# Two attention layers with routed expert blocks on one token stream

A Trainium2 kernel in raw Bass, and a series of changes to it. Each change is traced through the code, then its result is given.

Each layer's attention runs as eight groups of four heads, with PE, ACT, DVE, the pool engine and SP each following its own instruction stream and meeting only on semaphores. While PE makes group G's transposed scores and value products, it also fills a two-slot PSUM ring with score tiles of group G + 1, from which DVE takes row maxima and counts `ring_free`. ACT exponentiates the scores, copies bank 7 into `Osb` and issues a DMA of the softmax sums to `sums`; DVE inverts them, SP writes them back into `Osb`, and an "R" ring unit spreads them so that DVE can write the normalised result to `OT`. `ring_plan` fixes at which step each ring unit stands, and SP's `feed` reloads the double-buffered stacks and bias behind counts of PE's progress.

## The inputs

The reference program's inputs, by name, type and shape:

~~~text
L0_attn_x: float32 [2, 1024, 128]
L0_attn_Wq: float32 [128, 128]
L0_attn_bq: float32 [128]
L0_attn_Wk: float32 [128, 128]
L0_attn_bk: float32 [128]
L0_attn_Wv: float32 [128, 128]
L0_attn_bv: float32 [128]
L0_attn_Wp: float32 [128, 128]
L0_attn_bp: float32 [128]
L0_attn_bias_table: float32 [249, 16]
L0_attn_temperature: float32 [1]
L0_ffn_router_w: float32 [8, 128]
L0_ffn_expert_bias: float32 [8]
L0_ffn_w1: float32 [8, 256, 128]
L0_ffn_w3: float32 [8, 256, 128]
L0_ffn_w2: float32 [8, 128, 256]
L0_ffn_sw1: float32 [2, 256, 128]
L0_ffn_sw3: float32 [2, 256, 128]
L0_ffn_sw2: float32 [2, 128, 256]
L1_attn_W_Q: float32 [128, 128]
L1_attn_W_K: float32 [128, 128]
L1_attn_W_V: float32 [128, 128]
L1_attn_W_O: float32 [128, 128]
L1_ffn_ln1_w: float32 [128]
L1_ffn_ln1_b: float32 [128]
L1_ffn_ln2_w: float32 [128]
L1_ffn_ln2_b: float32 [128]
L1_ffn_smha_sim: float32 [128, 8]
L1_ffn_smha_gates: float32 [8]
L1_ffn_q_proj: float32 [8, 128, 128]
L1_ffn_k_proj: float32 [8, 128, 128]
L1_ffn_v_proj: float32 [8, 128, 128]
L1_ffn_o_proj: float32 [8, 128, 128]
L1_ffn_moe_sim: float32 [128, 8]
L1_ffn_moe_gates: float32 [8]
L1_ffn_w1: float32 [8, 128, 128]
L1_ffn_w2: float32 [8, 128, 128]
~~~

## The kernel

This version passes the check below. Parts that the changes do not touch are left out, as marked.

~~~python
import math
from contextlib import ExitStack
import concourse.bass as bass
from concourse import mybir
F32 = mybir.dt.float32
BF16 = mybir.dt.bfloat16
ALU = mybir.AluOpType
ACT = mybir.ActivationFunctionType
AX = mybir.AxisListType
P = 128
C = 128
BATCH, SEQ = 2, 1024
TOK = BATCH * SEQ
NT = TOK // P
NC = TOK // 512
HEADS, HD = 16, 8
HG = 4
NG = HEADS // HG
GROUPS = BATCH * NG
KT = SEQ // P
PARTS = 3
STACK = PARTS * PARTS * HD
HID = 256
EXP = 8
FFN_SEQ = EXP + 2
REL = 249
DREV = 384
NEG = -1.0e30
LN_EPS = 1e-5
class Chain:
    def __init__(self, eng, sem):
        self.eng, self.sem, self.n, self.term = eng, sem, 0, 0
    def link(self, ins):
        self.n += 1
        ins.then_inc(self.sem, 1)
        self.eng.wait_ge(self.sem, self.term + self.n)
    def enter(self, it, per):
        self.start, self.per, self.term = self.n, per, it * per
    def leave(self, iters):
        assert self.n - self.start == self.per, (self.n - self.start, self.per)
        self.n, self.term = self.start + self.per * iters, 0
def t_steps(layer):
    if layer == 0:
        return [(h, k, 0) for h in range(2) for k in range(KT)]
    return [(h, k, max(0, k - 4 * h) * P) for h in range(2) for k in range(4 * h + 4)]
def s_units(layer):
    order = list(range(2, KT)) + [0, 1]
    return [(j, q, SEQ if layer == 0 else (q + 1) * P) for q in order for j in range(HG)]
def ring_plan(layer, carry, s_phase, t_phase):
    steps = t_steps(layer)
    n = len(steps)
    plan = [[] for _ in range(n)]
    first_of_half1 = next(i for i, s in enumerate(steps) if s[0] == 1)
    if carry:
        plan[3].append(("Q", 1))
        plan[5].append(("R", 1))
    if t_phase:
        plan[first_of_half1 + 3].append(("Q", 0))
        plan[first_of_half1 + 5].append(("R", 0))
    if s_phase:
        units = s_units(layer)
        span = n - 2 if t_phase else n
        total, done, at = sum(u[2] for u in units), 0, 0
        for u in units:
            while at < span - 1 and done >= total * (at + 1) / span:
                at += 1
            plan[at].append(("S", u))
            done += u[2]
        plan[span if t_phase else span - 1].append(("M",))
    return plan
def block_net(nc, a, out):
    ctx = ExitStack()
    with ctx:
        def sb(name, shape, dt=F32):
            return ctx.enter_context(nc.sbuf_tensor(name, shape, dt))
        def sem(name):
            return ctx.enter_context(nc.semaphore(name))
        def dram(name, shape, dt):
            return nc.dram_tensor(name, shape, dt).ap()
# ... lines 80 to 83 left out
        PS = ctx.enter_context(nc.psum_tensor("PS", [P, 8 * 512], F32))
        def bank(n, lo=0, hi=512):
            return PS[:, n * 512 + lo:n * 512 + hi]
# ... lines 87 to 116 left out
        def at(kib, size):
            return arena[:, kib * 256:(kib + size) * 256]
        def bf(kib, size):
            return at(kib, size).bitcast(BF16)
        stack = {n: bf(k, 16).rearrange("p (s j t) -> p s j t", s=2, j=HG)
                 for n, k in (("Sq", 0), ("Sk", 16), ("Tq", 32), ("Tk", 48))}
        V = at(64, 8).rearrange("p (g k c) -> p g k c", g=GROUPS, k=KT)
# ... lines 124 to 127 left out
        OT = at(100, 32).rearrange("p (g q) -> p g q", g=GROUPS)
# ... lines 129 to 157 left out
        PT = at(128, 16).rearrange("p (k q) -> p k q", k=KT)
# ... lines 159 to 164 left out
        temp, qscale = cols[:, 7:8], cols[:, 8:9]
        x_in = [sem(f"x_in{c}") for c in range(NC)]
        w_in, fw_in, tbl_in = sem("w_in"), sem("fw_in"), sem("tbl_in")
        zero_done, const_done = sem("zero_done"), sem("const_done")
# ... lines 169 to 172 left out
        tr_ps, tr_ev = sem("tr_ps"), sem("tr_ev")
        q_ps, k_ps, v_ps = sem("q_ps"), sem("k_ps"), sem("v_ps")
        q_ev, k_ev, v_ev = sem("q_ev"), sem("k_ev"), sem("v_ev")
        hi_done, rest_done, mid_done, split_done = sem("hi_done"), sem("rest_done"), sem("mid_done"), sem("split_done")
        qk_stored = [sem(f"qk_stored{l}") for l in range(2)]
        drev_ready, drev_stored = sem("drev_ready"), sem("drev_stored")
        lg_ps, gx_ready, ge_ready, comb_ready, cb_ps, cb_ev = (sem(n) for n in (
            "lg_ps", "gx_ready", "ge_ready", "comb_ready", "cb_ps", "cb_ev"))
        comb_stored = sem("comb_stored")
        sq_ready, gate_exp, gneg = sem("sq_ready"), sem("gate_exp"), sem("gneg")
        f_w = [sem(f"f_w{s}") for s in range(2)]
        f_c = [sem(f"f_c{s}") for s in range(2)]
        h_ps, a_made, g_made, y_done, y_ev = (sem(n) for n in ("h_ps", "a_made", "g_made", "y_done", "y_ev"))
        att = [{n: sem(f"{n}{l}") for n in (
            "ones_set", "s_ld0", "s_ld1", "t_ld0", "t_ld1", "h_ld0", "h_ld1", "m_ld",
            "ring_full", "ring_free", "st_ps", "e_done", "av_done", "o_ev", "m_ready", "v_staged", "sum_in0", "sum_in1", "sum_inv", "rrow_in", "pj_ps", "pj_ev")}
            for l in range(2)]
        rw_in, rw2_in = sem("rw_in"), sem("rw2_in")
        x_made, x_used, x_ev, vt_ps, vt_ev = (sem(n) for n in ("x_made", "x_used", "x_ev", "vt_ps", "vt_ev"))
        s1_ps, s1_max, s1_exp, s1_p, pt_ps, pt_ev, o1_ps, o1_ev = (sem(n) for n in (
            "s1_ps", "s1_max", "s1_exp", "s1_p", "pt_ps", "pt_ev", "o1_ps", "o1_ev"))
        ox_made, ox_used, hs_ev = sem("ox_made"), sem("ox_used"), sem("hs_ev")
        i_ps, i_gelu, i_g, i_used, moe_ps, moe_ev = (sem(n) for n in ("i_ps", "i_gelu", "i_g", "i_used", "moe_ps", "moe_ev"))
        fin_silu, fin_x, fin_ps, fin_ev, stored = (sem(n) for n in ("fin_silu", "fin_x", "fin_ps", "fin_ev", "stored"))
        W_LOADS = 28
        NS = [len(t_steps(l)) for l in range(2)]
        UNITS = len(s_units(0)) + 1
        def ring_base(G):
            return UNITS if isinstance(G, int) and G == 0 else (G - 1) * (UNITS + 2) + (2 * UNITS + 1)
        def ring_after_s(G):
            return UNITS if isinstance(G, int) and G == 0 else (G - 1) * (UNITS + 2) + (2 * UNITS + 1)
        def groups(eng, body, chain=None, per=0):
            body(0, 0, False, True)
            with eng.Fori(0, 3) as it:
                if chain:
                    chain.enter(it, per)
                body(it * 2 + 1, 1, True, True)
                body(it * 2 + 2, 0, True, True)
            if chain:
                chain.leave(3)
            body(GROUPS - 1, 1, True, False)
        block = ctx.enter_context(nc.Block())
        @block.sync
        def _(sp):
# ... lines 217 to 221 left out
            for l in range(2):
# ... lines 223 to 226 left out
                for j in range(HG):
                    sp.dma_start(wo[32 * j:32 * j + HD, l, :, :], w_v[j]).then_inc(w_in, 16)
                    n += 1
            for k, name in enumerate(("router_T", "L1_ffn_smha_sim", "L1_ffn_moe_sim")):
# ... lines 231 to 246 left out
            def store_qk(l):
                for which, sp32, dr, order in ((0, qsp, q_dram[l], (0, 1, 2, 0, 1)), (1, ksp, k_dram[l], (0, 1, 2))):
                    sp.wait_ge(split_done, 2 * l + which + 1)
                    for n_, part in enumerate(order):
                        for b in range(BATCH):
                            dst = dr[b * NG:(b + 1) * NG, :, n_, :, :].rearrange("g j d t -> (g j) d t")
                            sp.dma_start(dst, sp32[:, part, b * SEQ:(b + 1) * SEQ]).then_inc(qk_stored[l], 16)
            def load_stack(l, which, G, parity):
                ld = att[l][f"{which.lower()}_ld{parity}"]
                for j in range(HG):
                    for name, dr, np_, step in (("q", q_dram[l], PARTS + 2, 1), ("k", k_dram[l], PARTS, 0)):
                        src = bass.AP(tensor=dr.tensor, offset=G * (HG * np_ * HD * SEQ) + j * np_ * HD * SEQ,
                                      ap=[[step * HD * SEQ, PARTS], [SEQ, PARTS * HD], [1, SEQ]])
                        sp.dma_start(stack[which + name][0:STACK, parity, j, :], src).then_inc(ld, 16)
            def load_bias(G, parity):
                for j in range(HG):
                    src = bass.AP(tensor=drev_dram.tensor, offset=G * (HG * PARTS * DREV) + j * PARTS * DREV,
                                  ap=[[1, P], [DREV, PARTS], [1, 256]])
                    sp.dma_start(Hst[:, parity, j, :, :], src).then_inc(att[0][f"h_ld{parity}"], 16)
            def load_max(l, G, parity):
                A = att[l]
                sp.wait_ge(A["m_ready"], G + 1)
                for part in range(PARTS):
                    dst = stack["Tq"][STACK + part:STACK + part + 1, parity, :, :].rearrange("p j (q t) -> p (j q) t", t=P)
                    sp.dma_start(dst, mrow[:, part, :]).then_inc(A["m_ld"], 16)
            def attention_loads(l):
                A = att[l]
                sp.wait_ge(A["ones_set"], 1)
                sp.wait_ge(qk_stored[l], 16 * 16)
                if l == 0:
                    sp.wait_ge(drev_stored, 16 * PARTS * BATCH)
                load_stack(l, "S", 0, 0)
                if l == 0:
                    load_bias(0, 0)
                load_stack(l, "T", 0, 0)
                load_stack(l, "S", 1, 1)
                if l == 0:
                    load_bias(1, 1)
                load_stack(l, "T", 1, 1)
            def attention_feed(l):
                A = att[l]
                NSJ = NS[l] * HG
                def sums_back(G, half):
                    sp.wait_ge(A["sum_inv"], G * 2 + (half + 1))
                    sp.dma_start(Osb[HD:P:32, half, :].rearrange("j (c e) -> j c e", e=16), rsums[:, half, :]).then_inc(A["rrow_in"], 16)
                def feed(G, parity, first, s_next, t_next):
                    load_max(l, G, parity)
                    if l == 0 and not first and t_next:
                        sp.wait_ge(A["st_ps"], G * NSJ)
                        load_bias(G + 1, 1 - parity)
                    if not first:
                        sums_back(G - 1, 1)
                    if l == 1 and not first and t_next:
                        sp.wait_ge(A["st_ps"], G * NSJ)
                    if s_next:
                        sp.wait_ge(A["ring_full"], ring_after_s(G))
                        load_stack(l, "S", G + 2, parity)
                    if not first and t_next:
                        load_stack(l, "T", G + 1, 1 - parity)
                    sums_back(G, 0)
                feed(0, 0, True, True, False)
                with sp.Fori(0, 2) as it:
                    feed(it * 2 + 1, 1, False, True, True)
                    feed(it * 2 + 2, 0, False, True, True)
                feed(5, 1, False, True, True)
                feed(6, 0, False, False, True)
                feed(7, 1, False, False, False)
                sums_back(GROUPS - 1, 1)
            store_qk(0)
            sp.wait_ge(drev_ready, 1)
# ... lines 317 to 322 left out
            sp.wait_ge(comb_stored, 16)
            sp.wait_ge(qk_stored[0], 16 * 16)
            comb_rows = comb_dram[0].rearrange("(e t) k -> e (t k)", e=EXP)
            def load_gate(e, slot):
                sp.dma_start(cwb[:, slot, :], comb_rows[e].partition_broadcast(P)).then_inc(f_c[slot], 16)
            load_gate(0, 1)
            def next_expert(n, slot, routed):
                sp.wait_ge(y_done, n * 8 + 8)
                sp.dma_start(fw0[:, slot, 0:768], a["ffn_w"][n + 2]).then_inc(f_w[slot], 16)
                if routed:
                    load_gate(n + 1, slot)
# ... lines 334 to 339 left out
            attention_feed(0)
            sp.wait_ge(y_ev, NC)
            for n_, name in enumerate(("q_proj", "k_proj", "v_proj", "o_proj", "w1", "w2")):
                sp.dma_start(fw[:, n_ * 1024:(n_ + 1) * 1024].rearrange("p (e c) -> p e c", e=EXP),
# ... lines 344 to 349 left out
            sp.wait_ge(comb_stored, 32)
            sp.wait_ge(att[1]["pj_ev"], NC)
            rows = comb_dram[1].rearrange("(e t) k -> e (t k)", e=EXP)
            for e in range(EXP):
# ... lines 354 to 361 left out
            for c in range(NC):
                sp.wait_ge(fin_ev, c + 1)
                sp.dma_start(o_v[:, 4 * c:4 * c + 4, :], otok[:, 4 * c:4 * c + 4, :]).then_inc(stored, 16)
            sp.wait_ge(stored, 16 * NC)
        @block.gpsimd
        def _(pool):
# ... lines 368 to 387 left out
            def attention(l):
                A = att[l]
                if l == 0:
                    pool.wait_ge(split_done, 2)
                    pool.wait_ge(cb_ev, 1)
                else:
                    pool.wait_ge(cb_ev, 2)
                pool.wait_ge(v_ev, 4 * (l + 1))
                own.link(g.memset(Vst[:, :, :, :, :], 0.0))
                own.link(g.memset(Vst[:, :, :, :, HD:HD + 1], 1.0))
                g.memset(stack["Tk"][64:96, :, :, :], 1.0).then_inc(A["ones_set"], 1)
                pool.wait_ge(A["ones_set"], 1)
                def stage(G, parity):
                    src = V[:, G, :, :].rearrange("p k (j c) -> p k j c", j=HG)
                    g.tensor_copy(Vst[:, parity, :, :, 0:HD], src).then_inc(A["v_staged"], 1)
                def body(G, parity, carry, s_phase):
                    if s_phase:
                        if carry:
                            pool.wait_ge(A["av_done"], G * NS[l])
                        stage(G + 1, 1 - parity)
                stage(0, 0)
                groups(pool, body)
            attention(0)
            attention(1)
        @block.scalar
        def _(act):
            s = nc.scalar
            def copies(first, dst, count_from):
                for c in range(NC):
                    act.wait_ge(tr_ps, count_from + c + 1)
                    s.activation(dst(c), bank(first + c), ACT.Copy).then_inc(tr_ev, 1)
            def split_hi(l):
                for n, (src, dst) in enumerate(((q32, qsp), (k32, ksp))):
                    act.wait_ge(q_ev if n == 0 else k_ev, 4 * (l + 1))
                    s.activation(dst[:, 0, :], src, ACT.Copy).then_inc(hi_done, 1)
                for n, (src, dst) in enumerate(((q32, qsp), (k32, ksp))):
                    act.wait_ge(rest_done, 2 * l + n + 1)
                    s.activation(dst[:, 1, :], src, ACT.Copy).then_inc(mid_done, 1)
            def gate_exps(n):
                act.wait_ge(gx_ready, n)
                s.activation(gated[:, :, :], gated[:, :, :], ACT.Exp).then_inc(ge_ready, 1)
            def attention(l):
                A = att[l]
                steps = t_steps(l)
                n_exp = len(steps) * HG
                def evac(G, half):
                    if half == 0:
                        act.wait_ge(A["av_done"], G * len(steps) + sum(1 for x in steps if x[0] == 0))
                    else:
                        act.wait_ge(A["av_done"], (G + 1) * len(steps))
                    s.activation(Osb[:, half, :], bank(7), ACT.Copy).then_inc(A["o_ev"], 1)
                    act.wait_ge(A["o_ev"], G * 2 + (half + 1))
                    act.dma_start(sums[:, half, :], Osb[HD:P:32, half, :].rearrange("j (c e) -> j c e", e=16)).then_inc(A[f"sum_in{half}"], 16)
                def body(G, parity, carry, s_phase):
                    first_of_half1 = next(i for i, x in enumerate(steps) if x[0] == 1)
                    for i, (h, kt, off) in enumerate(steps):
                        for j in range(HG):
                            m = HG * i + j
                            act.wait_ge(A["st_ps"], G * n_exp + m + 1)
                            if i >= 2:
                                act.wait_ge(A["av_done"], G * len(steps) + i - 1)
                            elif carry:
                                act.wait_ge(A["av_done"], G * len(steps) + i - 1)
                            w = 512 - off
                            s.activation(Pr[:, m % 8, 0:w], bank(4 + m % 3, 0, w), ACT.Exp).then_inc(A["e_done"], 1)
                        if i == 0 and carry:
                            act.wait_ge(A["ring_free"], ring_base(G))
                            evac(G - 1, 1)
                        if i == first_of_half1:
                            if carry:
                                act.wait_ge(A["ring_free"], ring_base(G))
                            evac(G, 0)
                groups(act, body)
                act.wait_ge(A["ring_free"], ring_base(GROUPS - 1) + 2)
                evac(GROUPS - 1, 1)
            def root_var(n):
                act.wait_ge(var_ready, n)
                s.activation(small[:, 2, :], small[:, 1, :], ACT.Sqrt).then_inc(rstd_ready, 1)
            def root_squares(n):
                act.wait_ge(ss_ready, n)
                s.activation(gl[:, n, 128:152], gl[:, n, 128:152], ACT.Sqrt).then_inc(norm_ready, 1)
# ... lines 469 to 479 left out
            def silu_units(n_term, base):
                for u in range(8):
                    act.wait_ge(h_ps, n_term + base + u + 1)
                    if not (isinstance(n_term, int) and base + u < 2):
                        act.wait_ge(g_made, n_term + base + u - 1)
                    s.activation(fa[:, u % 2, :], bank(2 * (u % 2)), ACT.Silu).then_inc(a_made, 1)
# ... lines 486 to 491 left out
            for c in range(NC):
                s.activation(n1T[:, 512 * c:512 * (c + 1)], bank(4 + c), ACT.Silu).then_inc(y_ev, 1)
            attention(0)
            copies(4, lambda c: xtok[:, 4 * c:4 * c + 4, :].rearrange("p t c -> p (t c)"), 8)
# ... lines 496 to 510 left out
            for c in range(NC):
                act.wait_ge(att[1]["pj_ps"], c + 1)
                if c == 0:
                    act.wait_ge(att[1]["v_staged"], GROUPS)
                s.activation(sT1[:, 512 * c:512 * (c + 1)], bank(c), ACT.Copy).then_inc(att[1]["pj_ev"], 1)
            with act.Fori(0, BATCH) as b:
                act.wait_ge(x_used, b * EXP + EXP)
# ... lines 518 to 521 left out
                for qt in range(KT):
# ... lines 523 to 528 left out
                    if qt in (4, 7):
                        half = 0 if qt == 4 else 1
                        act.wait_ge(o1_ps, b * 2 + half + 1)
                        s.activation(attnT[:, bass.ds(b * SEQ + 512 * half, 512)], bank(6 + half), ACT.Copy).then_inc(o1_ev, 1)
            copies(4, lambda c: xtok[:, 4 * c:4 * c + 4, :].rearrange("p t c -> p (t c)"), 20)
            root_var(4)
# ... lines 535 to 552 left out
        def _(dve):
# ... lines 554 to 575 left out
            def split_rest(l):
                for n, (src, dst) in enumerate(((q32, qsp), (k32, ksp))):
                    dve.wait_ge(hi_done, 2 * l + n + 1)
                    v.tensor_tensor(src, src, dst[:, 0, :], ALU.subtract).then_inc(rest_done, 1)
                for n, (src, dst) in enumerate(((q32, qsp), (k32, ksp))):
                    dve.wait_ge(mid_done, 2 * l + n + 1)
                    v.tensor_tensor(dst[:, 2, :], src, dst[:, 1, :], ALU.subtract).then_inc(split_done, 1)
            def per_token(x):
                return x.unsqueeze(2).to_broadcast([P, NT, EXP])
            def per_expert(x):
                return x.unsqueeze(1).to_broadcast([P, NT, EXP])
# ... lines 587 to 615 left out
            def gate_logits(n):
                dve.wait_ge(lg_ps, n + 1)
                v.tensor_copy(gl[:, n, 0:152], bank(4, 0, 152)).then_inc(ss_ready, 1)
                dve.wait_ge(norm_ready, n)
                own.link(v.tensor_scalar(gl[:, n, 128:152], gl[:, n, 128:152], 1e-12, None, ALU.max))
                own.link(v.reciprocal(gl[:, n, 128:152], gl[:, n, 128:152]))
                raw = gl[:, n, 0:128].rearrange("p (t e) -> p t e", e=EXP)
                own.link(v.tensor_tensor(lg[:, :, :], raw, per_token(gl[:, n, 128:144]), ALU.mult))
                own.link(v.tensor_tensor(lg[:, :, :], lg[:, :, :], per_expert(gl[:, n, 144:152]), ALU.mult))
                own.link(v.tensor_tensor(lg[:, :, :], lg[:, :, :], per_expert(erow[:, n, :]), ALU.subtract))
            def attention(l):
                A = att[l]
                def unit(U, parity, what):
                    dve.wait_ge(A["ring_full"], U + 1)
                    lo = 1024 * parity
                    if what[0] == "S":
                        j, q, w = what[1]
                        v.reduce_max(mx[:, j * KT + q:j * KT + q + 1], PS[:, lo:lo + w], axis=AX.X).then_inc(A["ring_free"], 1)
                    elif what[0] == "R":
                        G, half = what[1]
                        dst = OT[:, G, 512 * half:512 * (half + 1)]
                        v.tensor_tensor(dst, Osb[:, half, :], PS[:, lo:lo + 512], ALU.mult).then_inc(A["ring_free"], 1)
                    else:
                        G = what[1]
                        n = HG * KT
                        src = PS[0:n, lo:lo + P]
                        if not (isinstance(G, int) and G == 0):
                            dve.wait_ge(A["m_ld"], G * 48)
                        own.link(v.tensor_scalar(mrow[:, 0, :], src, -1.0, None, ALU.mult))
                        v.scalar_tensor_tensor(mres[:, :], src, -1.0, mrow[:, 0, :], ALU.mult, ALU.subtract).then_inc(A["ring_free"], 1)
                        dve.wait_ge(A["ring_free"], U + 1)
                        own.link(v.tensor_copy(mrow[:, 1, :], mres[:, :]))
                        v.tensor_tensor(mrow[:, 2, :], mres[:, :], mrow[:, 1, :], ALU.subtract).then_inc(A["m_ready"], 1)
                def invert(G, half):
                    dve.wait_ge(A[f"sum_in{half}"], G * 16 + 16)
                    v.reciprocal(rsums[:, half, :], sums[:, half, :]).then_inc(A["sum_inv"], 1)
                def units(G, U, parity, plan):
                    n = 0
                    for step in plan:
                        for what in step:
                            if what[0] == "Q":
                                invert(G - 1 if what[1] else G, what[1])
                                continue
                            if what[0] == "R":
                                what = ("R", (G - 1 if what[1] else G, what[1]))
                            if what[0] == "M":
                                what = ("M", G + 1)
                            unit(U + n, (parity + n) % 2, what)
                            n += 1
                def body(G, parity, carry, s_phase):
                    base = ring_base(G)
                    base_parity = ring_base(2 - parity if carry else 0) % 2
                    units(G, base, base_parity, ring_plan(l, carry, s_phase, True))
                units(-1, 0, 0, ring_plan(l, False, True, False))
                groups(dve, body, own, 4)
                invert(GROUPS - 1, 1)
                last = ring_base(GROUPS - 1) + 2
                unit(last, last % 2, ("R", (GROUPS - 1, 1)))
            def x_ready(c):
                dve.wait_ge(x_in[c], 16)
            layer_norm(1, xtok, ztok, x_ready)
            dve.wait_ge(w_in, 16 * (W_LOADS + 1))
            own.link(v.tensor_scalar(qscale, temp, 0.1, 10.0, ALU.max, ALU.min))
            own.link(v.tensor_scalar(qscale, qscale, math.sqrt(C), None, ALU.mult))
            own.link(v.reciprocal(qscale, qscale))
            for c in range(NC):
                dve.wait_ge(q_ps, c + 1)
                v.tensor_scalar(q32[:, 512 * c:512 * (c + 1)], bank(4 + c), bq, qscale, ALU.add, ALU.mult).then_inc(q_ev, 1)
            def values(l, first):
                for c in range(NC):
                    dve.wait_ge(v_ps, 4 * l + c + 1)
                    b, k0 = c // 2, 4 * (c % 2)
                    dst = V[:, b * NG:(b + 1) * NG, k0:k0 + 4, :].rearrange("p g k c -> p k g c")
                    src = bank(first + c).rearrange("p (k g c) -> p k g c", k=4, g=NG)
                    if l == 0:
                        bias = bvb[:, :].rearrange("p (g c) -> p g c", g=NG).unsqueeze(1).to_broadcast([P, 4, NG, 32])
                        v.tensor_tensor(dst, src, bias, ALU.add).then_inc(v_ev, 1)
                    else:
                        v.tensor_copy(dst, src).then_inc(v_ev, 1)
            values(0, 4)
# ... lines 696 to 713 left out
            def ffn_units(n_term, base, slot, routed):
                for u in range(8):
                    U = base + u
# ... lines 717 to 735 left out
            for c in range(NC):
                dve.wait_ge(att[0]["pj_ps"], c + 1)
                part = slice(512 * c, 512 * (c + 1))
                dve.wait_ge(y_ev, c + 1)
                own.link(v.scalar_tensor_tensor(n1T[:, part], bank(c), bp, n1T[:, part], ALU.add, ALU.mult))
                v.tensor_tensor(xT[:, part], xT[:, part], n1T[:, part], ALU.add).then_inc(att[0]["pj_ev"], 1)
            layer_norm(2, xtok, ztok, lambda c: dve.wait_ge(tr_ev, 8 + c + 1))
            dve.wait_ge(z_ready, 8)
            layer_norm(3, ztok, zz)
            for c in range(NC):
                dve.wait_ge(q_ps, 4 + c + 1)
                v.tensor_scalar(q32[:, 512 * c:512 * (c + 1)], bank(c), 1.0 / math.sqrt(HD), None, ALU.mult).then_inc(q_ev, 1)
            values(1, 0)
            split_rest(1)
            gate_logits(1)
            gate(1)
            attention(1)
            dve.wait_ge(att[1]["pj_ev"], NC)
            dve.wait_ge(rw_in, 16 * EXP)
            with dve.Fori(0, BATCH) as b:
# ... lines 756 to 815 left out
        def _(pe):
            def mm(out_, lhsT, rhs, start=True, stop=True):
                return nc.tensor.matmul(out_, lhsT, rhs, start=start, stop=stop)
            def transposes(src, first, ready):
                for c in range(NC):
                    ready(c)
                    for k in range(4):
                        ins = nc.tensor.transpose(bank(first + c, P * k, P * (k + 1)), src(4 * c + k), ident[:, :])
                    ins.then_inc(tr_ps, 1)
            def project(l, w, first, done, ready):
                for c in range(NC):
                    ready(c)
                    mm(bank(first + c), w[:, l, :], xnT[:, 512 * c:512 * (c + 1)]).then_inc(done, 1)
            def project_v(l, first, ready):
                for c in range(NC):
                    ready(c)
                    for k in range(4):
                        t = 4 * c + k
                        ins = mm(bank(first + c, P * k, P * (k + 1)), xnT[:, t * P:(t + 1) * P], wv[:, l, :])
                    ins.then_inc(v_ps, 1)
            def comb_T(n, b_):
                pe.wait_ge(comb_ready, n + 1)
                nc.tensor.transpose(bank(b_, 0, P), comb[:, :, :].rearrange("p e t -> p (e t)"), ident[:, :]).then_inc(cb_ps, 1)
            def gate_products(n, srcT):
                pe.wait_ge(sq_ready, n)
                pe.wait_ge(gneg, 1)
                sq = zz.rearrange("p t c -> p (t c)")
                for t in range(NT):
                    mm(bank(4, 8 * t, 8 * t + 8), srcT[:, t * P:(t + 1) * P], router[:, n, :])
                    mm(bank(4, 128 + t, 129 + t), sq[:, t * P:(t + 1) * P], ones[:, 0:1])
                mm(bank(4, 144, 152), ones[:, :], simsq[:, n - 1, :]).then_inc(lg_ps, 1)
            def attention(l):
                A = att[l]
# ... lines 849 to 851 left out
                def s_unit(U, parity, j, q, w, slot):
                    lo = 1024 * parity
                    queries = stack["Sq"][0:STACK, slot, j, q * P:(q + 1) * P]
                    for k0 in range(0, w, 512):
                        k1 = min(w, k0 + 512)
                        extra = []
                        if l == 0 and q < 2 and k0 == 512:
                            h0 = 256 if q == 0 else 384
                            extra = [(h0, flip[:, :], Hst[:, slot, j, part, 0:512 - h0]) for part in range(PARTS)]
                        if l == 1 and k1 == w:
                            extra = [(k1 - k0 - P, identb[:, :], mask_qk[:, :])]
                        ins = mm(PS[:, lo + k0:lo + k1], queries, stack["Sk"][0:STACK, slot, j, k0:k1], stop=not extra)
                        for n, (c0, lhsT, rhs) in enumerate(extra):
                            ins = mm(PS[:, lo + k0 + c0:lo + k1], lhsT, rhs, start=False, stop=n == len(extra) - 1)
                    ins.then_inc(A["ring_full"], 1)
                def unit(U, parity, what, slot):
                    if not (isinstance(U, int) and U < 2):
                        pe.wait_ge(A["ring_free"], U - 1)
                    if what[0] == "S":
                        s_unit(U, parity, *what[1], slot)
                    elif what[0] == "R":
                        G, half = what[1]
                        pe.wait_ge(A["rrow_in"], G * 32 + 16 * half + 16)
                        mm(PS[:, 1024 * parity:1024 * parity + 512], sel[:, :], Osb[:, half, :]).then_inc(A["ring_full"], 1)
                    else:
                        pe.wait_ge(A["ring_free"], U)
                        nc.tensor.transpose(PS[0:HG * KT, 1024 * parity:1024 * parity + P], mx[:, :], ident[:, :])\
                            .then_inc(A["ring_full"], 1)
                def st_step(G, i, parity, carry, heads):
                    h, kt, off = steps[i]
                    for j in heads:
                        m = HG * i + j
                        if m >= 3:
                            pe.wait_ge(A["e_done"], G * n_st + m - 2)
                        elif carry:
                            pe.wait_ge(A["e_done"], G * n_st)
                        w = 512 - off
                        q0 = 512 * h + off
                        dst = bank(4 + m % 3, 0, w)
                        extra = []
                        if l == 0 and h == 0 and kt == KT - 2:
                            extra = [(0, Hst[:, parity, j, part, 0:P], flip[:, :]) for part in range(PARTS)]
                        if l == 0 and h == 0 and kt == KT - 1:
                            extra = [(q * P, Hst[:, parity, j, part, P * (1 - q):P * (2 - q)], flip[:, :])
                                     for q in range(2) for part in range(PARTS)]
                        if l == 1 and kt * P == q0:
                            extra = [(0, identb[:, :], mask_kq[:, :])]
                        ins = mm(dst, stack["Tk"][0:STACK + PARTS, parity, j, kt * P:(kt + 1) * P],
                                 stack["Tq"][0:STACK + PARTS, parity, j, q0:q0 + w], stop=not extra)
                        for n, (c0, lhsT, rhs) in enumerate(extra):
                            ins = mm(bank(4 + m % 3, c0, c0 + P), lhsT, rhs, start=False, stop=n == len(extra) - 1)
                        ins.then_inc(A["st_ps"], 1)
                def av_step(G, i, parity):
                    h, kt, off = steps[i]
                    pe.wait_ge(A["e_done"], G * n_st + HG * (i + 1))
                    if i == 0:
                        pe.wait_ge(A["v_staged"], G + 1)
                        if not (isinstance(G, int) and G == 0):
                            pe.wait_ge(A["o_ev"], G * 2)
                    if i == half0:
                        pe.wait_ge(A["o_ev"], G * 2 + 1)
                    last = i + 1 == len(steps) or steps[i + 1][0] != h
                    for j in range(HG):
                        ins = mm(PS[32 * j:32 * (j + 1), 7 * 512 + off:8 * 512], Vst[:, parity, kt, j, :],
                                 Pr[:, (HG * i + j) % 8, 0:512 - off], start=kt == 0, stop=last)
                    ins.then_inc(A["av_done"], 1)
                def body(G, parity, carry, s_phase):
                    plan = ring_plan(l, carry, s_phase, True)
                    U = 0
                    base = ring_base(G)
                    base_parity = ring_base(2 - parity if carry else 0) % 2
                    for i in range(len(steps)):
                        if i == 0:
                            wait_loads("t", G, parity)
                            pe.wait_ge(A["m_ld"], G * 48 + 48)
                            if s_phase:
                                wait_loads("s", G + 1, 1 - parity)
                                if l == 0:
                                    wait_bias(G + 1, 1 - parity)
                        todo = [w for w in plan[i] if w[0] != "Q"]
                        for j in range(HG):
                            st_step(G, i, parity, carry, (j,))
                            if j == 1:
                                if i == 0 and carry:
                                    av_step(G - 1, len(steps) - 1, 1 - parity)
                                if i > 0:
                                    av_step(G, i - 1, parity)
                            now = len(todo) if j == HG - 1 else 0 if j == 1 and len(todo) < 3 else 1
                            for what in todo[:now]:
                                if what[0] == "R":
                                    what = ("R", (G - 1 if what[1] else G, what[1]))
                                unit(base + U, (base_parity + U) % 2, what, 1 - parity)
                                U += 1
                            todo = todo[now:]
                def wait_loads(which, G, parity):
                    pe.wait_ge(A[f"{which}_ld{parity}"], (G - parity) * 64 + 128)
                def wait_bias(G, parity):
                    pe.wait_ge(A[f"h_ld{parity}"], (G - parity) * 32 + 64)
# ... lines 950 to 952 left out
                U = 0
# ... lines 954 to 960 left out
                unit(last, last % 2, ("R", (GROUPS - 1, 1)), 0)
                pe.wait_ge(A["ring_free"], last + 1)
                for c in range(NC):
                    for g in range(NG):
                        ins = mm(bank(c), wo[:, l, g, :], OT[:, (c // 2) * NG + g, 512 * (c % 2):512 * (c % 2 + 1)],
                                 start=g == 0, stop=g == NG - 1)
                    ins.then_inc(A["pj_ps"], 1)
            pe.wait_ge(const_done, 1)
            transposes(lambda t: xtok[:, t, :], 4, lambda c: pe.wait_ge(x_in[c], 16))
# ... lines 970 to 979 left out
            def up(n_term, U, u, slot, ready):
                if u == 0:
                    pe.wait_ge(f_w[slot], ready)
                if not (isinstance(n_term, int) and U < 2):
                    pe.wait_ge(g_made, n_term + U - 1)
                x = xnT[:, 512 * (u // 2):512 * (u // 2 + 1)]
                w0 = 128 * (u % 2)
                mm(bank(2 * (u % 2)), fw0[:, slot, w0:w0 + 128], x)
                mm(bank(2 * (u % 2) + 1), fw0[:, slot, 256 + w0:256 + w0 + 128], x).then_inc(h_ps, 1)
            def down(n_term, U, u, slot, first, last):
                pe.wait_ge(g_made, n_term + U + 1)
                w0 = 512 + 128 * (u % 2)
                mm(bank(4 + u // 2), fw0[:, slot, w0:w0 + 128], fg[:, u % 4, :], start=first and u % 2 == 0,
                   stop=last and u % 2 == 1).then_inc(y_done, 1)
            def expert(n_term, base, slot, ready, first=False, last=False, carry=False, flush=True):
                for u in range(8):
                    if u >= 2:
# ... lines 997 to 1010 left out
            expert(0, 72, 1, 16 * 5, last=True)
            pe.wait_ge(y_ev, NC)
            attention(0)
            transposes(lambda t: xT[:, t * P:(t + 1) * P], 4, lambda c: pe.wait_ge(att[0]["pj_ev"], c + 1))
            transposes(lambda t: ztok[:, t, :], 0, lambda c: pe.wait_ge(z_ready, 4 + c + 1))
            transposes(lambda t: zz[:, t, :], 4, lambda c: pe.wait_ge(z_ready, 8 + c + 1))
# ... lines 1017 to 1025 left out
            pe.wait_ge(fw_in, 16 * 6)
            pe.wait_ge(att[1]["pj_ev"], NC)
            with pe.Fori(0, BATCH) as b:
                for e in range(EXP):
# ... lines 1030 to 1050 left out
                def p_transposes(qt):
                    pe.wait_ge(s1_p, b * KT + qt + 1)
                    if qt:
                        pe.wait_ge(pt_ev, b * KT + qt)
                    for k in range(qt + 1):
                        ins = nc.tensor.transpose(PS[:, 2048 + k * P:2048 + (k + 1) * P], P1[:, qt % 2, k * P:(k + 1) * P], ident[:, :])
                    ins.then_inc(pt_ps, 1)
                def values(half):
                    pe.wait_ge(pt_ev, b * KT + 4 * half + 4)
                    for kt in range(4 * half + 4):
                        off = max(0, kt - 4 * half) * P
                        ins = mm(bank(6 + half, off, 512), vtok[:, kt, :], PT[:, kt, off:512], start=kt == 0, stop=kt == 4 * half + 3)
                    ins.then_inc(o1_ps, 1)
# ... lines 1064 to 1083 left out
            with pe.Fori(0, BATCH) as b:
                for u in range(2 * EXP + 2):
                    if u < 2 * EXP:
                        e, c = u // 2, u % 2
                        if u >= 4:
                            pe.wait_ge(i_gelu, b * 16 + u - 3)
                        mm(bank(u % 4), fw1[:, e, :], xnT[:, bass.ds(b * SEQ + 512 * c, 512)]).then_inc(i_ps, 1)
                    if u >= 2:
                        e, c = (u - 2) // 2, u % 2
                        pe.wait_ge(i_g, b * 16 + u - 1)
                        mm(bank(4 + c), fw2[:, e, :], gg[:, (u - 2) % 4, :], start=e == 0, stop=e == EXP - 1).then_inc(i_used, 1)
            for c in range(NC):
                pe.wait_ge(fin_x, c + 1)
# ... lines 1097 to 1100 left out
_NAMES = ["L0_attn_x", "L0_attn_Wq", "L0_attn_bq", "L0_attn_Wk", "L0_attn_bk", "L0_attn_Wv", "L0_attn_bv", "L0_attn_Wp",
# ... lines 1102 to 1104 left out
def kernel(**inputs):
# ... lines 1106 to 1114 left out
    def experts(w1, w3, w2):
        down = w2.transpose(0, 2, 1).reshape(w2.shape[0], 2, 128, 128).transpose(0, 2, 1, 3).reshape(w2.shape[0], 128, 256)
        return np.concatenate([w1.transpose(0, 2, 1), w3.transpose(0, 2, 1), down], axis=2)
# ... lines 1118 to 1122 left out
    for name, value in laid.items():
        value = np.ascontiguousarray(value)
        arrays["in_" + name] = value
        args[name] = nc.dram_tensor("in_" + name, value.shape, mybir.dt.from_np(value.dtype), kind="ExternalInput").ap()
    out = nc.dram_tensor("out_x", (BATCH, SEQ, C), F32, kind="ExternalOutput").ap()
# ... lines 1128 to 1131 left out
~~~

## The check

Each version is built for the chip and then run in the instruction-level simulator with its race detector on. The run must end, and the outputs must be finite and agree with the reference within bounds. A version can fail by a data race (a PSUM bank conflict among them), a semaphore race, a deadlock, NaN or inf, wrong values, a read of memory that it has not written, or a refusal by the build. The simulator fills memory that was never written with NaN and refuses most reads of bytes that still belong to an earlier tile.

## Change 1, to the kernel above

~~~diff
--- before.py
+++ after.py
@@ -185,7 +185,7 @@
         h_ps, a_made, g_made, y_done, y_ev = (sem(n) for n in ("h_ps", "a_made", "g_made", "y_done", "y_ev"))
         att = [{n: sem(f"{n}{l}") for n in (
             "ones_set", "s_ld0", "s_ld1", "t_ld0", "t_ld1", "h_ld0", "h_ld1", "m_ld",
-            "ring_full", "ring_free", "st_ps", "e_done", "av_done", "o_ev", "m_ready", "v_staged", "sum_in0", "sum_in1", "sum_inv", "rrow_in", "pj_ps", "pj_ev")}
+            "ring_full", "ring_free", "st_ps", "e_done", "av_done", "o_ev", "m_ready", "v_staged", "sum_in", "sum_inv", "rrow_in", "pj_ps", "pj_ev")}
             for l in range(2)]
         rw_in, rw2_in = sem("rw_in"), sem("rw2_in")
         x_made, x_used, x_ev, vt_ps, vt_ev = (sem(n) for n in ("x_made", "x_used", "x_ev", "vt_ps", "vt_ev"))
@@ -437,7 +437,7 @@
                         act.wait_ge(A["av_done"], (G + 1) * len(steps))
                     s.activation(Osb[:, half, :], bank(7), ACT.Copy).then_inc(A["o_ev"], 1)
                     act.wait_ge(A["o_ev"], G * 2 + (half + 1))
-                    act.dma_start(sums[:, half, :], Osb[HD:P:32, half, :].rearrange("j (c e) -> j c e", e=16)).then_inc(A[f"sum_in{half}"], 16)
+                    act.dma_start(sums[:, half, :], Osb[HD:P:32, half, :].rearrange("j (c e) -> j c e", e=16)).then_inc(A["sum_in"], 16)
                 def body(G, parity, carry, s_phase):
                     first_of_half1 = next(i for i, x in enumerate(steps) if x[0] == 1)
                     for i, (h, kt, off) in enumerate(steps):
@@ -646,15 +646,15 @@
                         dve.wait_ge(A["ring_free"], U + 1)
                         own.link(v.tensor_copy(mrow[:, 1, :], mres[:, :]))
                         v.tensor_tensor(mrow[:, 2, :], mres[:, :], mrow[:, 1, :], ALU.subtract).then_inc(A["m_ready"], 1)
-                def invert(G, half):
-                    dve.wait_ge(A[f"sum_in{half}"], G * 16 + 16)
+                def invert(n, half):
+                    dve.wait_ge(A["sum_in"], n * 16 + 16)
                     v.reciprocal(rsums[:, half, :], sums[:, half, :]).then_inc(A["sum_inv"], 1)
                 def units(G, U, parity, plan):
                     n = 0
                     for step in plan:
                         for what in step:
                             if what[0] == "Q":
-                                invert(G - 1 if what[1] else G, what[1])
+                                invert(G * 2 - what[1], what[1])
                                 continue
                             if what[0] == "R":
                                 what = ("R", (G - 1 if what[1] else G, what[1]))
@@ -668,7 +668,7 @@
                     units(G, base, base_parity, ring_plan(l, carry, s_phase, True))
                 units(-1, 0, 0, ring_plan(l, False, True, False))
                 groups(dve, body, own, 4)
-                invert(GROUPS - 1, 1)
+                invert(2 * GROUPS - 1, 1)
                 last = ring_base(GROUPS - 1) + 2
                 unit(last, last % 2, ("R", (GROUPS - 1, 1)))
             def x_ready(c):
~~~

The change replaces the semaphores `sum_in0` and `sum_in1` with one `sum_in` per layer, and `invert` now waits on a running count over both halves. Two things are to be checked: whether the count passed to `invert` names the transfer that fills the half of `sums` it reads, and whether each transfer counted on `sum_in` has landed before `evac` issues the next, in every group of both layers.

`evac` issues its transfers in the order (0, 0), (0, 1), (1, 0), so (G, half) is number 2G + half. `invert(G * 2 - what[1], what[1])` passes 2G for half 0 and 2(G - 1) + 1 for the carried half 1, and the tail passes 15. The count names the right transfer.

ACT never waits on `sum_in`. Half 1 transfers stand behind `ring_free` counts that cover the R unit of half 0. A half 0 transfer must follow DVE's inversion at `plan[3]`. In layer 0 half 1 starts at step 8, after the dependent R unit in `plan[5]`. In layer 1 it starts at step 4. Groups 1 to 6 have S units in `plan[4]` that wait for DVE, but group 7 has `s_phase` False.

There `evac(7, 0)` needs only PE's step 4, `av_done` 88 and `ring_free` 277, all possible before `invert(13, 1)` passes its wait for 13 * 16 + 16. Two transfers then share `sum_in` in flight. The Trainium skill (DMA: Bandwidth & Descriptors) says the later one's increments can fill the count, so the reciprocal may read `sums[:, 1, :]` early.

Verdict: it fails with a semaphore race.

Result: the version failed with a semaphore race.

~~~text
SemaphoreRace: Activation (I-3188) increments semaphore 189:sum_in1 from 224 to 240 and is not ordered after DVE (I-5103)'s wait for it >= 224, which can be met by Activation (I-3135) (incremented it to 224) and also by this update: on hardware the wait may pass after either.
~~~

## Change 2, to the kernel above

~~~diff
--- before.py
+++ after.py
@@ -291,13 +291,12 @@
                     sp.dma_start(Osb[HD:P:32, half, :].rearrange("j (c e) -> j c e", e=16), rsums[:, half, :]).then_inc(A["rrow_in"], 16)
                 def feed(G, parity, first, s_next, t_next):
                     load_max(l, G, parity)
-                    if l == 0 and not first and t_next:
-                        sp.wait_ge(A["st_ps"], G * NSJ)
-                        load_bias(G + 1, 1 - parity)
                     if not first:
                         sums_back(G - 1, 1)
-                    if l == 1 and not first and t_next:
+                    if not first and t_next:
                         sp.wait_ge(A["st_ps"], G * NSJ)
+                        if l == 0:
+                            load_bias(G + 1, 1 - parity)
                     if s_next:
                         sp.wait_ge(A["ring_full"], ring_after_s(G))
                         load_stack(l, "S", G + 2, parity)
~~~

The change merges the two `st_ps` waits in `feed` into one placed after `sums_back(G - 1, 1)`, and issues layer 0's `load_bias(G + 1, 1 - parity)` there. Two things are to be checked: whether the `Hst` slot that `load_bias` overwrites has no reader left, and whether `sums_back(G - 1, 1)` can finish without anything that PE does only after `wait_bias(G + 1, 1 - parity)`.

`load_bias(G + 1, 1 - parity)` overwrites the `Hst` slot that group G - 1's score products read; that group's S units ran earlier still, before body G - 1. Directly in front stands `sp.wait_ge(A["st_ps"], G * NSJ)`, 64 increments per layer 0 group, one on each head's last matmul. The slot has no reader left.

In layer 0's `feed` for group 1, `sums_back(0, 1)` waits for `sum_inv` 2. That increment is `invert(0, 1)`, which DVE runs at `plan[3]` of group 1, behind the S units of `plan[0]`. It also needs `evac(0, 1)`, which ACT issues after the exponentials of group 1's step 0.

PE opens group 1 with `wait_bias(2, 0)`, for 2 * 32 + 64 = 128 on `h_ld0`. `load_bias(0, 0)` gave 4 * 16 = 64, and the rest comes from `load_bias(2, 0)`, now behind `sums_back(0, 1)` on SP. So PE waits for SP, SP waits for DVE's reciprocal, and DVE waits for PE's first S unit of group 1. The circle is closed and the run cannot end.

Verdict: it deadlocks.

Result: the version deadlocked.

~~~text
DeadlockException: Deadlock detected!
simulate(): machine quiescent with 6 timeline(s) still parked — deadlock:
  Core 0: PE waits for SP, SP waits for DVE, DVE waits for PE.
  The program has branches, so an instruction said to be still to come may never run.
  Core 0: PE is stuck at I-6501 (RegisterAlu, just before kernel.py:817): h_ld00 (Sem157) is 64 and must be >= 128. SP I-255 (DMACopy, kernel.py:265) would add 16, but comes 3 instructions after I-245, where SP is stuck; 7 more instructions would add to it.
  Core 0: SP is stuck at I-245 (DMACopy, kernel.py:291): sum_inv0 (Sem170) is 1 and must be >= 2. DVE I-4007 (Reciprocal, kernel.py:650) would add 1, but comes 14 instructions after I-3977, where DVE is stuck; 6 more instructions would add to it.
[cut]
~~~

## Change 3, to the kernel above

~~~diff
--- before.py
+++ after.py
@@ -185,7 +185,7 @@
         h_ps, a_made, g_made, y_done, y_ev = (sem(n) for n in ("h_ps", "a_made", "g_made", "y_done", "y_ev"))
         att = [{n: sem(f"{n}{l}") for n in (
             "ones_set", "s_ld0", "s_ld1", "t_ld0", "t_ld1", "h_ld0", "h_ld1", "m_ld",
-            "ring_full", "ring_free", "st_ps", "e_done", "av_done", "o_ev", "m_ready", "v_staged", "sum_in0", "sum_in1", "sum_inv", "rrow_in", "pj_ps", "pj_ev")}
+            "ring_full", "ring_free", "st_ps", "e_done", "av_done", "o_ev", "m_ready", "v_staged", "rrow_zero", "sum_in", "sum_inv", "rrow_in", "pj_ps", "pj_ev")}
             for l in range(2)]
         rw_in, rw2_in = sem("rw_in"), sem("rw2_in")
         x_made, x_used, x_ev, vt_ps, vt_ev = (sem(n) for n in ("x_made", "x_used", "x_ev", "vt_ps", "vt_ev"))
@@ -288,16 +288,18 @@
                 NSJ = NS[l] * HG
                 def sums_back(G, half):
                     sp.wait_ge(A["sum_inv"], G * 2 + (half + 1))
-                    sp.dma_start(Osb[HD:P:32, half, :].rearrange("j (c e) -> j c e", e=16), rsums[:, half, :]).then_inc(A["rrow_in"], 16)
+                    row = OT[HD:P:32, G, 512 * half:512 * (half + 1)]
+                    sp.dma_start(row.rearrange("j (c e) -> j c e", e=16), rsums[:, half, :]).then_inc(A["rrow_in"], 16)
                 def feed(G, parity, first, s_next, t_next):
                     load_max(l, G, parity)
-                    if l == 0 and not first and t_next:
+                    if not first and t_next:
                         sp.wait_ge(A["st_ps"], G * NSJ)
-                        load_bias(G + 1, 1 - parity)
-                    if not first:
+                        if l == 0:
+                            load_bias(G + 1, 1 - parity)
+                    if first:
+                        sp.wait_ge(A["rrow_zero"], 1)
+                    else:
                         sums_back(G - 1, 1)
-                    if l == 1 and not first and t_next:
-                        sp.wait_ge(A["st_ps"], G * NSJ)
                     if s_next:
                         sp.wait_ge(A["ring_full"], ring_after_s(G))
                         load_stack(l, "S", G + 2, parity)
@@ -406,6 +408,10 @@
                             pool.wait_ge(A["av_done"], G * NS[l])
                         stage(G + 1, 1 - parity)
                 stage(0, 0)
+                pool.wait_ge(qk_stored[l], 16 * 16)
+                if l == 0:
+                    pool.wait_ge(y_ev, NC)
+                g.memset(OT[:, :, :], 0.0).then_inc(A["rrow_zero"], 1)
                 groups(pool, body)
             attention(0)
             attention(1)
@@ -437,7 +443,7 @@
                         act.wait_ge(A["av_done"], (G + 1) * len(steps))
                     s.activation(Osb[:, half, :], bank(7), ACT.Copy).then_inc(A["o_ev"], 1)
                     act.wait_ge(A["o_ev"], G * 2 + (half + 1))
-                    act.dma_start(sums[:, half, :], Osb[HD:P:32, half, :].rearrange("j (c e) -> j c e", e=16)).then_inc(A[f"sum_in{half}"], 16)
+                    act.dma_start(sums[:, half, :], Osb[HD:P:32, half, :].rearrange("j (c e) -> j c e", e=16)).then_inc(A["sum_in"], 16)
                 def body(G, parity, carry, s_phase):
                     first_of_half1 = next(i for i, x in enumerate(steps) if x[0] == 1)
                     for i, (h, kt, off) in enumerate(steps):
@@ -646,15 +652,15 @@
                         dve.wait_ge(A["ring_free"], U + 1)
                         own.link(v.tensor_copy(mrow[:, 1, :], mres[:, :]))
                         v.tensor_tensor(mrow[:, 2, :], mres[:, :], mrow[:, 1, :], ALU.subtract).then_inc(A["m_ready"], 1)
-                def invert(G, half):
-                    dve.wait_ge(A[f"sum_in{half}"], G * 16 + 16)
+                def invert(n, half):
+                    dve.wait_ge(A["sum_in"], n * 16 + 16)
                     v.reciprocal(rsums[:, half, :], sums[:, half, :]).then_inc(A["sum_inv"], 1)
                 def units(G, U, parity, plan):
                     n = 0
                     for step in plan:
                         for what in step:
                             if what[0] == "Q":
-                                invert(G - 1 if what[1] else G, what[1])
+                                invert(G * 2 - what[1], what[1])
                                 continue
                             if what[0] == "R":
                                 what = ("R", (G - 1 if what[1] else G, what[1]))
@@ -668,7 +674,7 @@
                     units(G, base, base_parity, ring_plan(l, carry, s_phase, True))
                 units(-1, 0, 0, ring_plan(l, False, True, False))
                 groups(dve, body, own, 4)
-                invert(GROUPS - 1, 1)
+                invert(2 * GROUPS - 1, 1)
                 last = ring_base(GROUPS - 1) + 2
                 unit(last, last % 2, ("R", (GROUPS - 1, 1)))
             def x_ready(c):
@@ -872,7 +878,7 @@
                     elif what[0] == "R":
                         G, half = what[1]
                         pe.wait_ge(A["rrow_in"], G * 32 + 16 * half + 16)
-                        mm(PS[:, 1024 * parity:1024 * parity + 512], sel[:, :], Osb[:, half, :]).then_inc(A["ring_full"], 1)
+                        mm(PS[:, 1024 * parity:1024 * parity + 512], sel[:, :], OT[:, G, 512 * half:512 * (half + 1)]).then_inc(A["ring_full"], 1)
                     else:
                         pe.wait_ge(A["ring_free"], U)
                         nc.tensor.transpose(PS[0:HG * KT, 1024 * parity:1024 * parity + P], mx[:, :], ident[:, :])\
~~~

The change sends the reciprocal sums to rows of a zeroed `OT` instead of `Osb`, counts both halves on one `sum_in`, and moves layer 1's `st_ps` wait before `sums_back`. Two things are to be checked: whether `evac` issues each `sums` transfer only after the previous one on `sum_in` has landed, and whether the `OT` memset is ordered against every other use of those bytes.

ACT never waits on `sum_in`, so its other waits must order the transfers. Transfer 2G + 1 stands behind a `ring_free` count that covers the R unit of (G, 0). Transfer 2G must follow `invert(2G - 1, 1)`, which DVE runs at `plan[3]`. Layer 1 starts half 1 at step 4, while the R unit that needs this inversion is in `plan[5]`. In groups 1 to 6, S units in `plan[4]` make PE wait for DVE. Group 7 has `s_phase` False and `t_next` False, so neither S units nor the moved `st_ps` wait exist there. `evac(7, 0)` passes on PE's step 4, `av_done` 88 and `ring_free` 277 while `invert(13, 1)` may still await 14 * 16. Increments of transfer 14 can satisfy that wait: a semaphore race.

The memset is followed by `rrow_zero`, on which SP waits before its first `sums_back`. The R matmul waits on `rrow_in`, and DVE's write on `ring_full`. Layer 1's memset waits for `qk_stored[1]`, behind the DVE's `pj_ps` waits of layer 0. The printed uses of `OT` are ordered.

Verdict: it fails with a semaphore race.

Result: the version failed with a semaphore race.

~~~text
SemaphoreRace: Activation (I-3255) increments semaphore 191:sum_in1 from 224 to 240 and is not ordered after DVE (I-5170)'s wait for it >= 224, which can be met by Activation (I-3202) (incremented it to 224) and also by this update: on hardware the wait may pass after either.
~~~

## Change 4, to the kernel above

~~~diff
--- before.py
+++ after.py
@@ -185,7 +185,7 @@
         h_ps, a_made, g_made, y_done, y_ev = (sem(n) for n in ("h_ps", "a_made", "g_made", "y_done", "y_ev"))
         att = [{n: sem(f"{n}{l}") for n in (
             "ones_set", "s_ld0", "s_ld1", "t_ld0", "t_ld1", "h_ld0", "h_ld1", "m_ld",
-            "ring_full", "ring_free", "st_ps", "e_done", "av_done", "o_ev", "m_ready", "v_staged", "sum_in0", "sum_in1", "sum_inv", "rrow_in", "pj_ps", "pj_ev")}
+            "ring_full", "ring_free", "st_ps", "e_done", "av_done", "o_ev", "m_ready", "v_staged", "rrow_zero", "sum_in", "sum_inv", "rrow_in", "pj_ps", "pj_ev")}
             for l in range(2)]
         rw_in, rw2_in = sem("rw_in"), sem("rw2_in")
         x_made, x_used, x_ev, vt_ps, vt_ev = (sem(n) for n in ("x_made", "x_used", "x_ev", "vt_ps", "vt_ev"))
@@ -406,6 +406,10 @@
                             pool.wait_ge(A["av_done"], G * NS[l])
                         stage(G + 1, 1 - parity)
                 stage(0, 0)
+                pool.wait_ge(qk_stored[l], 16 * 16)
+                if l == 0:
+                    pool.wait_ge(y_ev, NC)
+                g.memset(OT[:, :, :], 0.0).then_inc(A["rrow_zero"], 1)
                 groups(pool, body)
             attention(0)
             attention(1)
@@ -437,7 +441,7 @@
                         act.wait_ge(A["av_done"], (G + 1) * len(steps))
                     s.activation(Osb[:, half, :], bank(7), ACT.Copy).then_inc(A["o_ev"], 1)
                     act.wait_ge(A["o_ev"], G * 2 + (half + 1))
-                    act.dma_start(sums[:, half, :], Osb[HD:P:32, half, :].rearrange("j (c e) -> j c e", e=16)).then_inc(A[f"sum_in{half}"], 16)
+                    act.dma_start(sums[:, half, :], Osb[HD:P:32, half, :].rearrange("j (c e) -> j c e", e=16)).then_inc(A["sum_in"], 16)
                 def body(G, parity, carry, s_phase):
                     first_of_half1 = next(i for i, x in enumerate(steps) if x[0] == 1)
                     for i, (h, kt, off) in enumerate(steps):
@@ -646,15 +650,15 @@
                         dve.wait_ge(A["ring_free"], U + 1)
                         own.link(v.tensor_copy(mrow[:, 1, :], mres[:, :]))
                         v.tensor_tensor(mrow[:, 2, :], mres[:, :], mrow[:, 1, :], ALU.subtract).then_inc(A["m_ready"], 1)
-                def invert(G, half):
-                    dve.wait_ge(A[f"sum_in{half}"], G * 16 + 16)
+                def invert(n, half):
+                    dve.wait_ge(A["sum_in"], n * 16 + 16)
                     v.reciprocal(rsums[:, half, :], sums[:, half, :]).then_inc(A["sum_inv"], 1)
                 def units(G, U, parity, plan):
                     n = 0
                     for step in plan:
                         for what in step:
                             if what[0] == "Q":
-                                invert(G - 1 if what[1] else G, what[1])
+                                invert(G * 2 - what[1], what[1])
                                 continue
                             if what[0] == "R":
                                 what = ("R", (G - 1 if what[1] else G, what[1]))
@@ -668,7 +672,7 @@
                     units(G, base, base_parity, ring_plan(l, carry, s_phase, True))
                 units(-1, 0, 0, ring_plan(l, False, True, False))
                 groups(dve, body, own, 4)
-                invert(GROUPS - 1, 1)
+                invert(2 * GROUPS - 1, 1)
                 last = ring_base(GROUPS - 1) + 2
                 unit(last, last % 2, ("R", (GROUPS - 1, 1)))
             def x_ready(c):
@@ -872,7 +876,7 @@
                     elif what[0] == "R":
                         G, half = what[1]
                         pe.wait_ge(A["rrow_in"], G * 32 + 16 * half + 16)
-                        mm(PS[:, 1024 * parity:1024 * parity + 512], sel[:, :], Osb[:, half, :]).then_inc(A["ring_full"], 1)
+                        mm(PS[:, 1024 * parity:1024 * parity + 512], sel[:, :], OT[:, G, 512 * half:512 * (half + 1)]).then_inc(A["ring_full"], 1)
                     else:
                         pe.wait_ge(A["ring_free"], U)
                         nc.tensor.transpose(PS[0:HG * KT, 1024 * parity:1024 * parity + P], mx[:, :], ident[:, :])\
~~~

The change zeroes `OT` on the pool engine, makes the "R" matmul read `OT` instead of `Osb`, and counts both halves of `sums` on one `sum_in`. Two things are to be checked: whether the `OT` rows that `sel` picks hold the reciprocals that `sums_back` stores, and whether the memset counted on `rrow_zero` is ordered before every later access to `OT`.

`sums_back` is untouched and stores the reciprocals through `Osb[HD:P:32, half, :]`. `OT` is written by the pool memset and by DVE's R product, and DVE writes a slice only after PE's R matmul has read it. Whichever rows `sel` picks, no reciprocal is there. After the memset the slice is zero, so the normalised result is zero too. That fault shows only when the outputs are compared.

The memset increments `rrow_zero`, and no line waits on it. The first R matmul is in layer 0, group 0, at `plan[13]`. It waits for `rrow_in` 16, raised by SP's DMA into `Osb`, and `sums_back` waits only on `sum_inv`. PE's latest pool signal is `v_staged` 1 from `stage(0, 0)`, which stands in front of the memset. `v_staged` 2 comes behind it, but PE asks for 2 only in group 1.

So this matmul reads `OT` bytes that the memset may still be writing: a data race. The shared `sum_in` is a further fault, since `evac(7, 0)` in layer 1 is not ordered after `invert(13, 1)`, but that comes a layer later.

Verdict: it fails with a data race.

Result: the version failed with a data race.

~~~text
RaceCondition: Single-core race (core 0)
READ(arena) without proper synchronization with prior op WRITE(arena) which is Pool instruction #26, but this READ is only synchronized with Pool instructions through #25.
Prior Instruction I-912 :  PL Memset wait:S[y_ev]>=4 out=[dt.float32@arena_set+25600:[[36864, 128], [1, 8192]]] mode=Const constant=0  update:S[rrow_zero0]++1
Current Instruction I-6445 :  PE Matmult wait:S[rrow_in0]>=16 out=[dt.float32@PS_set+1024:[[4096, 128], [1, 512]]] in=[dt.float32@arena_set+25600:[[36864, 128], [1, 512]], dt.float32@sel_set:[[128, 128], [1, 128]]] start_tensor_calc=True stop_tensor_calc=True tile_size=(128, 128) tile_position=(0, 0)  update:S[ring_full0]++1
~~~

## Change 5, to the kernel above

~~~diff
--- before.py
+++ after.py
@@ -291,13 +291,12 @@
                     sp.dma_start(Osb[HD:P:32, half, :].rearrange("j (c e) -> j c e", e=16), rsums[:, half, :]).then_inc(A["rrow_in"], 16)
                 def feed(G, parity, first, s_next, t_next):
                     load_max(l, G, parity)
-                    if l == 0 and not first and t_next:
+                    if not first and t_next:
                         sp.wait_ge(A["st_ps"], G * NSJ)
-                        load_bias(G + 1, 1 - parity)
+                        if l == 0:
+                            load_bias(G + 1, 1 - parity)
                     if not first:
                         sums_back(G - 1, 1)
-                    if l == 1 and not first and t_next:
-                        sp.wait_ge(A["st_ps"], G * NSJ)
                     if s_next:
                         sp.wait_ge(A["ring_full"], ring_after_s(G))
                         load_stack(l, "S", G + 2, parity)
~~~

The change merges the two `st_ps` waits in `feed` into one before `sums_back(G - 1, 1)`, so layer 1 waits there earlier, and keeps `load_bias` behind it for layer 0. Two things are to be checked: whether `st_ps` can reach `G * NSJ` without the transfer of `sums_back(G - 1, 1)`, and whether `load_stack(l, "T", G + 1, 1 - parity)` still follows the last read of its slot.

The merged wait runs for G from 1 to 6. `st_ps` reaches `G * NSJ` (64 per group in layer 0, 48 in layer 1) at the last score product of body G - 1. The R units in that body need `rrow_in` only from `sums_back(G - 2, 1)` and `sums_back(G - 1, 0)`, both issued in `feed` before group G. The transfer of `sums_back(G - 1, 1)` is first needed at `plan[5]` of body G. Moreover its `sum_inv` wait depends on `evac(G - 1, 1)`, which ACT issues after step 0 of group G, when `st_ps` is already past `G * NSJ`. Waiting earlier closes no circle.

`load_stack(l, "T", G + 1, 1 - parity)` fills the slot that group G - 1's score products read. It stays on SP behind the same `st_ps` wait, with `sums_back` between. Each head's last matmul carries one increment, and the Trainium skill (TensorE: Matmul & The Clock Gate) states that matmuls complete in program order, so the count covers every read of the slot. Layer 0's `load_bias` keeps the same wait in front of it.

Verdict: it passes the check.

Result: the version passed the check.
